# A change to a kernel

A Trainium2 kernel in raw Bass. Each change is traced through the code before it is run; then its result is given, and at the end why.

## The inputs

From the reference program:

~~~python
kernel_name = 'mk_adaln_ffn_d2_seqx_r8_6ee376'
~~~

The reference program's inputs, by name, type and shape:

~~~text
x: float32 [32, 128, 128]
fside_BxS_0: float32 [32, 128]
cond_1024: float32 [32, 128]
L0_cond_coeffs: float32 [3, 3, 3]
L0_ffn_Wg: float32 [128, 8]
L0_ffn_bg: float32 [8]
L0_ffn_W1: float32 [8, 128, 256]
L0_ffn_b1: float32 [8, 256]
L0_ffn_W2: float32 [8, 256, 128]
L0_ffn_b2: float32 [8, 128]
L1_cond_Wx: float32 [128, 128]
L1_cond_Wh: float32 [128, 128]
L1_cond_b: float32 [128]
L1_ffn_ln_scale: float32 [128]
L1_ffn_ln_bias: float32 [128]
L1_ffn_gate_w: float32 [8, 128]
L1_ffn_Wg: float32 [8, 128, 256]
L1_ffn_Wu: float32 [8, 128, 256]
L1_ffn_Wd: float32 [8, 256, 128]
L1_ffn_sWg: float32 [128, 256]
L1_ffn_sWu: float32 [128, 256]
L1_ffn_sWd: float32 [256, 128]
~~~

## The kernel

This version passes the check below. Parts that the changes do not touch are left out, as marked.

~~~python
from contextlib import ExitStack
import concourse.bass as bass
from concourse import mybir
ALU = mybir.AluOpType
ACT = mybir.ActivationFunctionType
F32 = mybir.dt.float32
F32R = mybir.dt.float32r
I32 = mybir.dt.int32
U32 = mybir.dt.uint32
AX_X = mybir.AxisListType.X
P = 128
B, T, D = 32, 128, 128
E, HID, TOPK = 8, 256, 2
NC = HID // P
STEPS = 16
BLK = STEPS * B
# ... lines 17 to 24 stand in the diff
ROW_GATE, ROW_LNS, ROW_LNB, ROW_CB, ROW_H0 = 0, 8, 9, 10, 32
SPLIT = 6
ALL_SLOTS, FULL_SLOTS = TOPK * TOK // P + E - 1, 40
assert FULL_SLOTS <= TOPK * SPLIT * BLK // P - (E - 1)
SLOTS = ALL_SLOTS, FULL_SLOTS, ALL_SLOTS - FULL_SLOTS
SHARED_SLOTS = NT
READ = 4
# ... lines 32 to 35 left out
ROW = D + 2
# ... lines 37 to 40 left out
STATE_RING, SILU_RING, ACT_RING = 4, 3, 4
CONSTS = {}
for _name, _size in (("ident", P), ("tri", P), ("ones", P), ("center", P), ("ramp", E), ("region", E), ("ids", GT * TOPK),
                     ("dest", max(LAYER_SLOTS)), ("full", TOK // P), ("upto", E * E), ("slot", max(WIDE)), ("power", NT), ("pad", ROW)):
    CONSTS[_name] = slice(sum(s.stop - s.start for s in CONSTS.values()),
                          sum(s.stop - s.start for s in CONSTS.values()) + _size)
# ... lines 47 to 56 left out
POST_AT = {"logits": 2, "one": 3, "two": 5, "gates": 8, "rows": 9, "ranks": 11, "blocks": 14, "slots": 16}
RANKS_ROW = POST_AT["ranks"] + AHEAD - SHARED_SLOTS
SCATTER_AT, PADS_AT = range(0, 2 * NT * TOPK), 32
# ... lines 60 to 63 left out
    return 2 * n
def step_col(s):
    return (s % 4) * P + (s // 4) * B
def ring_uses(place, size, count):
# ... lines 68 to 73 stand in the diff
    def __call__(self, ins):
        self.n += 1
        ins.then_inc(self.sem, 1)
        self.eng.wait_ge(self.sem, self.n)
def constant_tables():
    import numpy as np
    p, c = np.arange(P)[:, None], np.zeros((P, CONST_COLS), np.float32)
    c[:, CONSTS["ident"]] = np.eye(P)
    c[:, CONSTS["tri"]] = p < np.arange(P)
    c[:, CONSTS["ones"]] = 1.0
    c[:, CONSTS["center"]] = np.eye(P) - 1.0 / D
    c[:, CONSTS["ramp"]] = E - np.arange(E)
    c[:, CONSTS["region"]] = REGION * np.arange(E)
    t, k = np.divmod(np.arange(GT * TOPK), TOPK)
    c[:, CONSTS["ids"]] = t // NT * BLK + p * NT + t % NT + k * TOK
    c[:, CONSTS["dest"]] = TOPK * TOK + P * np.arange(max(LAYER_SLOTS)) + p
    c[:, CONSTS["full"]] = P * np.arange(TOK // P)
    c[:, CONSTS["upto"]] = np.tril(np.ones((E, E))).reshape(-1)
# ... lines 92 to 95 left out
def build(nc, consts, x, fside_BxS_0, cond_1024, L0_cond_coeffs, L0_ffn_Wg, L0_ffn_bg, L0_ffn_W1, L0_ffn_b1,
# ... lines 97 to 100 left out
    with ExitStack() as ctx:
        def sb(name, shape, dt=F32):
            return ctx.enter_context(nc.sbuf_tensor(name, shape, dt))
# ... lines 104 to 109 left out
        def carve(buf, *shapes):
            at = 0
            for shape in shapes:
                size = 1
                for s in shape:
                    size *= s
                part, at = buf[:, at:at + size], at + size
                if len(shape) == 2:
                    part = part.rearrange("p (a b) -> p a b", a=shape[0])
                elif len(shape) == 4:
                    part = part.rearrange("p (a b c d) -> p a b c d", a=shape[0], b=shape[1], c=shape[2])
                yield part
        banks = ctx.enter_context(nc.psum_tensor("banks", [P, 8, BLK], F32))
        poly_ps = [banks[:, k, :] for k in (0, 1, 2, 3, 5)]
        turn_x_ps, bank_c, bank_b = banks[:, 6, :], banks[:, 4, :], banks[:, 7, :]
        param_ps, logit_ps = bank_b[:, 2 * P:3 * P], bank_b[:, P:2 * P]
# ... lines 126 to 138 left out
        wgate0, gate_b0 = sb("wgate0", [P, E]), sb("gate_b0", [P, E])
        gate_b1, wgate1, wgate1c = sb("gate_b1", [P, E]), sb("wgate1", [P, E]), sb("wgate1c", [P, E])
        prow, pcol, lnb_tile = sb("prow", [P, P]), sb("pcol", [P, P]), sb("lnb_tile", [P, P])
        const_sb = sb("const_sb", [P, CONST_COLS])
        const = {k: const_sb[:, s] for k, s in CONSTS.items()}
        ident = const["ident"]
        coef, xpow = sb("coef", [96, 9]), sb("xpow", [96, D])
        ypow, scond, delta = sb("ypow", [96, 2, T]), sb("scond", [96, 3, T]), sb("delta", [96, B])
        hT, base = sb("hT", [P, (NB + 1) * BLK]), sb("base", [P, NB, BLK])
        parts_buf = sb("parts", [P, NB * TOPK * BLK])
        parts = parts_buf.rearrange("p (n k t) -> p n k t", n=NB, k=TOPK)
        sfac_buf, xT, hrow0 = carve(parts_buf, (3, BLK), (2, BLK), (2, GT, TOPK, ROW))
        sfac = sfac_buf[0:96, :, :]
        stream = sb("stream", [P, 3 * BLK])
        x1T, zt, z = (stream[:, k * BLK:(k + 1) * BLK] for k in range(3))
        hrow1, silu_out, gated, work = carve(first_w, (3, NT, TOPK, ROW), (2, BLK), (2, BLK), (1, 3 * BLK))
# ... lines 155 to 157 left out
        state_hi, state_lo = sb("state_hi", [P, STATE_RING, P], F32R), sb("state_lo", [P, STATE_RING, P], F32R)
        rt = {k: sb("rt_" + k, [P, GT, E]) for k in ("logit", "score", "one1", "d2", "two", "mask", "rank", "pick0", "pick1")}
        rt.update({k: sb("rt_" + k, [P, GT, E + 1]) for k in ("d", "th", "num", "den", "e")})
        rs = {k: sb("rs_" + k, [P, GT]) for k in ("m1", "s1", "s2", "sum", "top", "den", "inv")}
        picks = rt["pick0"], rt["pick1"]
        unused = sb("unused", [P, 1])
# ... lines 164 to 172 stand in the diff
        over, used = sb("over", [P, E]), sb("used", [P, E + 1])
        counts, ends, blocks = sb("counts", [P, E]), sb("ends", [P, E]), sb("blocks", [P, E])
        tables = [sb(f"table{k}", [P, PADS_AT_COL[k] + E], I32) for k in range(3)]
        rows = [next(carve(buf, (ROWS_RING, ROW))) for buf in (hT[:, BLK:], wgu)]
        silu_row, act_row, act_col = (sb(name, [P, size, HID]) for name, size in (
            ("silu_row", SILU_RING), ("act_row", ACT_RING), ("act_col", ACT_RING)))
        y_row, = carve(stream, (OUT_RING, D))
        y_dest = sb("y_dest", [P, OUT_RING], U32)
        state0 = sb("state0", [P, STATE_RING, P])
# ... lines 182 to 188 left out
        (x_turned, x_copied, poly_ready, poly_taken, z_ready, z_turned, z_copied, logits_ready) = [
            sem(s) for s in ("x_turned", "x_copied", "poly_ready", "poly_taken", "z_ready", "z_turned", "z_copied", "logits_ready")]
        rank_ready, rank_taken = by_layer("rank_ready"), by_layer("rank_taken")
        d_ready, th_ready, chosen_ready, gates_ready, pos_ready = [
            by_layer(s) for s in ("d_ready", "th_ready", "chosen_ready", "gates_ready", "pos_ready")]
# ... lines 194 to 196 left out
        scattered = [[[sem(f"scattered{k}{q}{pick}") for pick in range(TOPK)] for q in range(2 + k)] for k in range(2)]
# ... lines 198 to 203 left out
            by_layer(s) for s in ("turned", "state_ready", "up_ready", "slot_act", "act_turned", "act_copied", "result_ready", "y_ready")]
        one_added, summed = sem("one_added"), sem("summed")
        rows_in = [sem(f"rows_in{s}") for s in range(ROWS_RING)]
# ... lines 207 to 212 stand in the diff
            return layer and {SPLIT - 1: 1, NB - 1: 2}.get(n)
        def table_values(eng, d, at, count, most):
            return nc.values_load_multi_w_load_instructions(
                tables[d][0:1, bass.ds(at, count)], engines=[eng.engine], min_val=0, max_val=most,
                skip_runtime_bounds_check_because="the vector engine clamped the table's values")[1]
        def shared(w, part, c):
            return w[:, part * HID + c * P:part * HID + (c + 1) * P]
        x_quarters = x.rearrange("b (n q r) d -> q b n (r d)", n=NB, q=4)
        y_quarters = out.rearrange("b (n q r) d -> q b n (r d)", n=NB, q=4)
        result_rows = [r[0:TOPK * TOK, :].rearrange("(k n p r) d -> n p k (r d)", k=TOPK, n=NB, r=NT) for r in results]
        block = ctx.enter_context(nc.Block())
        @block.sync
        def _(sp):
            def load_x(first, blocks):
                for q in range(4):
                    sp.dma_start(base[q * B:(q + 1) * B, first:first + blocks, :], x_quarters[q][:, first:first + blocks, :]).then_inc(
                        x_in[first], 16)
            def finish_regions(d):
                sp.wait_ge(ends_ready[d], 1)
                for row in table_values(sp, d, PADS_AT_COL[d], E, PAD_ROWS - P):
                    sp.dma_start(regions[min(d, 1)][bass.ds(row, P), :], const["pad"]).then_inc(pads_done[d], 16)
            def slot_rows(d, middle=lambda: None):
                layer, start = min(d, 1), SLOTS[1] if d == 2 else 0
                sp.wait_ge(table_ready[d], 1)
                for j in range(SLOTS[d]):
# ... lines 238 to 247 stand in the diff
                    if r >= ROWS_RING:
                        sp.wait_ge(y_ready[layer], layer * SHARED_SLOTS + r - ROWS_RING + 1)
                    s = r % ROWS_RING
# ... lines 251 to 253 left out
            def results_landed(layer, count):
                for s in range(OUT_RING):
                    sp.wait_ge(results_out[s], 16 * (earlier(layer, s, OUT_RING) + ring_uses(s, OUT_RING, count)))
            def load_parts(n):
                sp.dma_start(parts[:, n, :, :], result_rows[1][n]).then_inc(parts1_in[n], 16)
            def load_weights():
                sp.dma_start(w1.rearrange("p (e h) -> p e h", e=E), L0_ffn_W1.rearrange("e d h -> d e h")).then_inc(w1_in, 16)
                for c in range(NC):
                    sp.dma_start(w2.rearrange("p (e c d) -> p e c d", c=NC, d=D)[:, :, c, :],
# ... lines 263 to 284 left out
            sp.dma_start(gate_b0[:, :], L0_ffn_bg.rearrange("(o e) -> o e", o=1).partition_broadcast(P).squeeze(1)).then_inc(small_in, 16)
# ... lines 286 to 290 left out
            for layer, d in ((0, 0), (1, 2)):
                sp.dma_start(regions[layer][PAD_ROWS:PAD_ROWS + P, :], const["pad"]).then_inc(pads_done[d], 16)
# ... lines 293 to 296 left out
            with sp.Fori(1, NB) as n:
                sp.wait_ge(parts0_in, 16 * n)
                sp.dma_start(parts[:, bass.ds(n, 1), :, :].squeeze(1), result_rows[0][bass.ds(n, 1)].squeeze(0)).then_inc(parts0_in, 16)
# ... lines 300 to 311 left out
        def _(pool):
            pool.memset(prow[:, :], 0.0).then_inc(cleared, 1)
            def factor(n, c):
                if n:
                    pool.wait_ge(poly_ready, 3 * n - c)
                src = scond[:, c, n * STEPS:(n + 1) * STEPS].rearrange("p (q r) -> p r q", q=4)
                pool.tensor_tensor(
                    sfac[:, c, :].rearrange("p (r q b) -> p r q b", r=4, q=4),
                    src.unsqueeze(3).to_broadcast([96, 4, 4, B]),
                    delta[:, :].unsqueeze(1).unsqueeze(1).to_broadcast([96, 4, 4, B]),
# ... lines 322 to 338 stand in the diff
            def scatter1(m):
                n, i = divmod(m, NT * TOPK)
                if i == 0:
                    pool.wait_ge(b_free, b_use(n) + 1)
                    pool.wait_ge(pos_ready[1], n + 1)
                    pool.sem_inc(scatter_go, 1)
                if n < SPLIT:
                    pool.wait_ge(h_done, scatter_step(m) + 1)
                send(1, n, *divmod(i, TOPK))
            def inv_std(n):
                pool.wait_ge(var_ready, n + 1)
                pool.tensor_tensor(rstd[:, :], var[:, :], const["power"], ALU.pow).then_inc(rstd_ready, 1)
# ... lines 351 to 353 left out
            def send_result(layer, r):
                s = r % OUT_RING
                pool.wait_ge(y_ready[layer], layer * SHARED_SLOTS + r + 1)
# ... lines 357 to 363 stand in the diff
                scatter0(g)
            for r in range(LAYER_SLOTS[0]):
                send_result(0, r)
# ... lines 367 to 371 left out
            for i in range(1, NB):
# ... lines 373 to 375 left out
                while m < SPLIT * NT * TOPK and scatter_step(m) < STEPS * (i + 1) + VAR_STEP:
# ... lines 377 to 379 left out
            for r in range(LAYER_SLOTS[1]):
                if r in SCATTER_AT:
                    scatter1(SPLIT * NT * TOPK + SCATTER_AT.index(r))
                send_result(1, r)
        @block.scalar
        def _(act):
            for a in range(3):
                act.dma_start(ypow[a * B:(a + 1) * B, 0, :], cond_1024).then_inc(cond_in, 16)
            for a in range(3):
                act.dma_start(coef[a * B:(a + 1) * B, :],
                              L0_cond_coeffs[a].rearrange("b c -> (b c)").unsqueeze(0).to_broadcast([B, 9])).then_inc(cond_in, 16)
# ... lines 391 to 394 left out
            def copy_x(n):
                act.wait_ge(x_turned, n + 1)
                if n >= 2:
# ... lines 398 to 415 stand in the diff
                cols_e = slice(e * 2 * HID, (e + 1) * 2 * HID)
                nc.scalar.copy(wgu_hi[:, cols_e], wgu[:, cols_e]).then_inc(wgu_cast, 1)
            def copy_turned0(j):
# ... lines 419 to 421 left out
                nc.scalar.copy(state0[:, j % STATE_RING, :], turned_ps[:, j % 2, 0:P]).then_inc(state_ready[0], 1)
# ... lines 423 to 427 left out
            def copy_act(layer, j):
# ... lines 429 to 431 left out
                nc.scalar.copy(act_col[:, j % ACT_RING, :], act_turned_ps[:, j % 2, 0:HID]).then_inc(act_copied[layer], 1)
# ... lines 433 to 448 left out
            def copy_x1(n):
                act.wait_ge(x1_turned, n + 1)
                nc.scalar.copy(x1T, bank_c).then_inc(x1_copied, 1)
            def copy_rows(n, p, k):
                if k == 0:
                    act.wait_ge(b_ready, b_use(n) + 1)
                    if n >= 3:
                        for pick in range(TOPK):
                            act.wait_ge(scattered[1][n % 3][pick], 16 * NT * (n // 3))
                ins = nc.scalar.copy(hrow1[:, n % 3, :, k, 0:D], bank_b.rearrange("p (t d) -> p t d", t=NT))
                if k == TOPK - 1:
                    ins.then_inc(b_free, 1)
# ... lines 461 to 479 left out
            def round_turned(r):
# ... lines 481 to 485 left out
                nc.scalar.copy(state_hi[:, r % STATE_RING, :], turned_ps[:, r % 2, 0:P]).then_inc(high_ready, 1)
# ... lines 487 to 491 left out
            def slots1():
                last, lag, count = NB - 1, ACT_LAG[1], SHARED_SLOTS + LAYER_SLOTS[1]
                for k in range(TOPK):
# ... lines 495 to 502 left out
                    if q == POST_AT["two"]:
                        router_tanh(1, last)
                for q in range(count - lag, count):
# ... lines 506 to 519 stand in the diff
                for n in nexts:
# ... lines 521 to 528 stand in the diff
            load_tables(ACT.Silu)
            copy_x1(0)
            for i in range(NB):
                stream_body(i, i % 2)
# ... lines 533 to 538 left out
        def _(dve):
            link = Chain(dve, dve_chain)
            def per_tile(v, n):
                return v[:, 0:n].unsqueeze(2).to_broadcast([P, n, E])
            def per_expert(v, n):
                return v[:, :].unsqueeze(1).to_broadcast([P, n, E])
            def factor(n, c):
                dve.wait_ge(poly_ready, 3 * n - c)
                src = scond[:, c, n * STEPS:(n + 1) * STEPS].rearrange("p (q r) -> p r q", q=4)
                dve.tensor_tensor(
                    sfac[:, c, :].rearrange("p (r q b) -> p r q b", r=4, q=4),
                    src.unsqueeze(3).to_broadcast([96, 4, 4, B]),
                    delta[:, :].unsqueeze(1).unsqueeze(1).to_broadcast([96, 4, 4, B]),
                    ALU.mult).then_inc(sfac_ready, 1)
            def factors(n):
                for c in (2, 1, 0):
                    factor(n, c)
            def condition(n):
                xb = xT[:, n % 2, :]
                dve.wait_ge(x_copied, n + 1)
                p2, p1, p0 = (poly_ps[(3 * n + k) % len(poly_ps)] for k in range(3))
                dve.wait_ge(poly_ready, 3 * n + 1)
                dve.tensor_tensor(zt, p2, xb, ALU.mult).then_inc(poly_taken, 1)
                dve.wait_ge(poly_ready, 3 * n + 2)
                dve.wait_ge(poly_taken, 2 * n + 1)
                dve.tensor_tensor(zt, p1, zt, ALU.add).then_inc(poly_taken, 1)
                dve.wait_ge(poly_taken, 2 * n + 2)
                link(dve.tensor_tensor(zt, zt, xb, ALU.mult))
                dve.wait_ge(poly_ready, 3 * n + 3)
                if n:
                    dve.wait_ge(logits_ready, n)
# ... lines 570 to 578 stand in the diff
                    ins = dve.bn_stats(stats[:, t, :], hrow1[:, n % 3, t, 0, 0:D])
                link(ins)
                for t in range(NT):
                    ins = dve.bn_aggr(moments[:, t, :], stats[:, t, :])
                link(ins)
                dve.tensor_scalar(var[:, :], moments[:, :, 1:2].squeeze(2), LN_EPS, None, ALU.add).then_inc(var_ready, 1)
            def logits1(n):
                use = b_use(n) + 1
                dve.wait_ge(b_ready, use + 1)
                dve.wait_ge(rstd_ready, n + 1)
                logit = rt["logit"][:, 0:NT, :]
                dve.tensor_tensor(logit, bank_b[:, 0:NT * E].rearrange("p (t e) -> p t e", e=E),
                                  per_tile(rstd, NT), ALU.mult).then_inc(b_free, 1)
# ... lines 592 to 598 stand in the diff
                link(dve.tensor_tensor(d, logit, per_tile(rs["m1"], tiles), ALU.subtract))
                link(dve.scalar_tensor_tensor(out=score, in0=d, scalar=0.0, in1=per_expert(const["ramp"], tiles), op0=ALU.is_ge, op1=ALU.mult))
                link(dve.tensor_reduce(rs["s1"][:, 0:tiles], score, AX_X, ALU.max))
                link(dve.tensor_tensor(one1, score, per_tile(rs["s1"], tiles), ALU.is_equal))
                link(dve.scalar_tensor_tensor(out=d2, in0=one1, scalar=NEG, in1=d, op0=ALU.mult, op1=ALU.add))
# ... lines 604 to 610 stand in the diff
                link(dve.tensor_reduce(rs["s2"][:, 0:tiles], score, AX_X, ALU.max))
                link(dve.tensor_tensor(two, score, per_tile(rs["s2"], tiles), ALU.is_equal))
                mask = rt["mask"]
                if layer == 0:
                    dve.tensor_tensor(mask[:, 0:tiles, :], one1, two, ALU.add).then_inc(chosen_ready[0], 1)
                else:
                    link(dve.tensor_tensor(mask[:, 0:tiles, :], one1, two, ALU.add))
                    now, after = before[n % 2], before[1 - n % 2]
                    for t in range(NT - 1):
                        link(dve.tensor_tensor(now[:, t + 1, :], now[:, t, :], mask[:, t, :], ALU.add))
                    dve.tensor_tensor(after[:, 0, :], now[:, NT - 1, :], mask[:, NT - 1, :], ALU.add).then_inc(chosen_ready[1], 1)
                    dve.wait_ge(chosen_ready[1], n + 1)
            def choose(layer, n):
# ... lines 624 to 630 stand in the diff
                link(dve.tensor_scalar(den, th, -1.0, 1.0, ALU.mult, ALU.add))
                dve.reciprocal(den, den)
                link(dve.tensor_scalar(num, th, 1.0, None, ALU.add))
                link(dve.tensor_tensor(e, num, den, ALU.mult))
                dve.tensor_scalar(rs["top"][:, 0:tiles], e2, 1.0, None, ALU.add)
                link(dve.tensor_reduce(rs["sum"][:, 0:tiles], rt["e"][:, 0:tiles, 0:E], AX_X, ALU.add))
                link(dve.scalar_tensor_tensor(out=rs["den"][:, 0:tiles], in0=rs["sum"][:, 0:tiles], scalar=(EPS0, EPS1)[layer],
# ... lines 638 to 659 stand in the diff
                                  per_expert(const["region"], tiles), ALU.add).then_inc(rank_taken[layer], 1)
                d = counted_after(layer, n)
                if d:
                    dve.tensor_scalar(counts[:, :], count_ps[d], 1.0 - P if d == 1 else 0.0, None, ALU.add).then_inc(count_taken, 1)
                    dve.wait_ge(count_taken, d)
                if layer == 0:
                    link(dve.tensor_reduce(new_choices[:, :], rt["mask"][:, 0:tiles, :].rearrange("p t e -> p e t"), AX_X, ALU.add))
                dve.wait_ge(rank_taken[layer], n + 1)
                for k, chosen in enumerate(("one1", "two")):
                    ins = dve.tensor_tensor(picks[k][:, 0:tiles, :], rank, rt[chosen][:, 0:tiles, :], ALU.mult)
                link(ins)
                if layer == 0 and n < NG - 1:
                    dve.tensor_tensor(choices[:, :], choices[:, :], new_choices[:, :], ALU.add)
# ... lines 673 to 679 stand in the diff
                    link(dve.tensor_copy(counts[:, :], count_ps[0]))
                link(dve.tensor_tensor(ends[:, :], counts[:, :], const["region"], ALU.add))
                dve.tensor_copy(tables[d][:, PADS_AT_COL[d]:], ends[:, :]).then_inc(ends_ready[d], 1)
                dve.wait_ge(ends_ready[d], 1)
            def find_blocks(d):
                by_full = [P, E, TOK // P]
                filled, upto_v, _, _ = temporaries(d)
                link(dve.tensor_tensor(filled[:, :, :], counts[:, :].unsqueeze(2).to_broadcast(by_full),
                                       const["full"].unsqueeze(1).to_broadcast(by_full), ALU.is_gt))
                link(dve.tensor_reduce(blocks[:, :], filled[:, :, :], AX_X, ALU.add))
                if d == 2:
                    link(dve.tensor_tensor(blocks[:, :], blocks[:, :], used[:, 0:E], ALU.subtract))
                link(dve.tensor_tensor(upto_v[:, :, :], blocks[:, :].unsqueeze(1).to_broadcast([P, E, E]),
                                       const["upto"].rearrange("p (a b) -> p a b", a=E), ALU.mult))
                link(dve.tensor_reduce(ends[:, :], upto_v[:, :, :], AX_X, ALU.add))
                if d == 1:
                    link(dve.tensor_scalar(over[:, :], ends[:, :], -float(FULL_SLOTS), 0.0, ALU.add, ALU.max))
                    link(dve.tensor_tensor(used[:, 0:E], blocks[:, :], over[:, :], ALU.subtract))
                    link(dve.tensor_scalar(used[:, 0:E], used[:, 0:E], 0.0, None, ALU.max))
                if d == 2:
                    link(dve.tensor_tensor(blocks[:, :], blocks[:, :], used[:, 0:E], ALU.add))
                    link(dve.tensor_tensor(blocks[:, :], blocks[:, :], used[:, 1:E + 1], ALU.subtract))
            def make_table(d):
                by_slot = [P, WIDE[d], E]
                _, _, passed, per_slot = temporaries(d)
# ... lines 705 to 725 left out
            def gate_result(layer, r, e=None):
# ... lines 727 to 736 left out
                dve.tensor_scalar(y, result, gate, None, ALU.mult).then_inc(y_ready[layer], 1)
# ... lines 738 to 757 left out
            def multiply(n, c):
# ... lines 759 to 763 left out
                dve.tensor_tensor(gated[:, c, :], silu_out[:, c, :], pair_ps[:, 1, :], ALU.mult).then_inc(prod_done, 1)
# ... lines 765 to 796 left out
            def multiply_slot(q):
# ... lines 798 to 800 left out
                dve.tensor_tensor(act_row[:, q % ACT_RING, :], silu_row[:, q % SILU_RING, :], up_ps[:, q % 2, HID:2 * HID],
                                  ALU.mult).then_inc(slot_act[1], 1)
            def add_shared_slot(q):
                dve.wait_ge(result_ready[1], q + 1)
                tile = base[:, NB - 1, q * P:(q + 1) * P]
                dve.tensor_tensor(tile, result_ps[:, q % 2, 0:D], tile, ALU.add).then_inc(y_ready[1], 1)
# ... lines 807 to 846 left out
            dve.memset(choices[:, :], 0.0)
# ... lines 848 to 850 left out
            link(dve.tensor_tensor(ypow[:, 1, :], ypow[:, 0, :], ypow[:, 0, :], ALU.mult))
            dve.tensor_tensor(xpow[64:96, :], xpow[64:96, :], xpow[64:96, :], ALU.mult)
            for c in range(3):
                link(dve.tensor_scalar(scond[:, c, :], ypow[:, 0, :], coef[:, 3 + c:4 + c], coef[:, c:c + 1], ALU.mult, ALU.add))
            for c in range(3):
                link(dve.scalar_tensor_tensor(out=scond[:, c, :], in0=ypow[:, 1, :], scalar=coef[:, 6 + c:7 + c],
                                              in1=scond[:, c, :], op0=ALU.mult, op1=ALU.add))
            dve.wait_ge(consts_in, 16)
            for g in range(3):
# ... lines 860 to 886 stand in the diff
            dve.wait_ge(gate1_ready, 1)
            dve.tensor_copy(gate_b1[:, :], gate1_ps[:, 0:E])
            dve.tensor_copy(wgate1c[:, :], gate1_ps[:, E:2 * E]).then_inc(gate1_taken, 1)
            for e in range(E):
                dve.wait_ge(wgu_cast, e + 1)
                cols_e = slice(e * 2 * HID, (e + 1) * 2 * HID)
# ... lines 893 to 903 left out
        def _(pe):
            def mm(dst, w, v, start=True, stop=True, **kw):
                return nc.tensor.matmul(dst, w, v, start=start, stop=stop, **kw)
            def turn(bank, tiles, ready):
                for t, tile in enumerate(tiles):
                    ins = nc.tensor.transpose(bank[:, t * P:(t + 1) * P], tile, ident)
                ins.then_inc(ready, 1)
            def turn_x(n):
                pe.wait_ge(x_in[load_of(n)], 4 * 16)
                if n:
                    pe.wait_ge(x_copied, n)
                turn(turn_x_ps, [base[:, n, t * P:(t + 1) * P] for t in range(NT)], x_turned)
            def polynomial(n):
                for c in (2, 1, 0):
                    pe.wait_ge(sfac_ready, 3 * n + 3 - c)
                    k = 3 * n + 2 - c
                    if k >= len(poly_ps):
                        last, power = divmod(k - len(poly_ps), 3)
                        pe.wait_ge(*((z_ready, last + 1) if power == 2 else (poly_taken, 2 * last + power + 1)))
                    mm(poly_ps[k % len(poly_ps)], xpow[:, :], sfac[:, c, :]).then_inc(poly_ready, 1)
            def rows_and_logits(n):
                pe.wait_ge(z_ready, n + 1)
# ... lines 926 to 948 stand in the diff
                pe.wait_ge(chosen_ready[1], n + 1)
                if n < NB - 1:
                    pe.wait_ge(rank_taken[1], n)
                    pe.wait_ge(x1_copied, min(n + 2 if n < SPLIT - 1 else n + 3, NB))
                if n == SPLIT:
                    pe.wait_ge(count_taken, 1)
                mm(dst, const["tri"], rt["mask"][:, 0:NT, :].rearrange("p t e -> p (t e)"), stop=False, skip_group_check=True)
                if d:
                    mm(count_ps[d], const["ones"], before[1 - n % 2][:, 0, :], start=False, skip_group_check=True)
# ... lines 958 to 964 stand in the diff
                s = r % ROWS_RING
                pe.wait_ge(rows_in[s], 16 * (earlier(layer, s, ROWS_RING) + r // ROWS_RING + 1))
                if r >= 2:
# ... lines 968 to 973 left out
                nc.tensor.transpose(turned_ps[:, r % 2, 0:P], rows[layer][:, s, 0:D], ident).then_inc(turned[layer], 1)
            def hidden_slot(j, e):
# ... lines 976 to 978 left out
                mm(up_ps[:, j % 2, 0:HID], state0[:, j % STATE_RING, :], w1[:, bass.ds(e * HID, HID)]).then_inc(up_ready[0], 1)
            def gate_and_up(q, e):
# ... lines 981 to 985 left out
                mm(up_ps[:, q % 2, :], state_hi[:, s, :], wgu_hi[:, expert], stop=False)
                mm(up_ps[:, q % 2, :], state_hi[:, s, :], wgu_lo[:, expert], start=False, stop=False)
                mm(up_ps[:, q % 2, :], state_lo[:, s, :], wgu_hi[:, expert], start=False).then_inc(up_ready[1], 1)
            def shared_gate_and_up(q):
# ... lines 990 to 993 left out
                mm(up_ps[:, q % 2, :], hT[:, hcols(NB - 1, q * P, P)], sw_raw[:, 0:2 * HID]).then_inc(up_ready[1], 1)
# ... lines 995 to 1001 left out
            def slot_down(layer, j, w, at):
# ... lines 1003 to 1007 left out
                for c in range(NC):
                    ins = mm(result_ps[:, j % 2, 0:D], act_col[:, j % ACT_RING, c * P:(c + 1) * P],
                             w[:, bass.ds(at + c * P, P)], start=(c == 0), stop=(c == NC - 1))
                ins.then_inc(result_ready[layer], 1)
# ... lines 1012 to 1071 left out
            def rnn_step(n, p, s):
                pe.wait_ge(h_done, STEPS * n + s + 1)
                prev = hT[:, hcols(n, step_col(s - 1), B)] if s else hT[:, hcols(n - 1, step_col(STEPS - 1), B)]
                mm(rnn_ps[:, p, step_col(s):step_col(s) + B], wh[:, :], prev, start=False, stop=True,
                   skip_group_check=True).then_inc(rnn_ready, 1)
# ... lines 1077 to 1081 left out
            def logits1(n, tiles):
                if tiles[0] == 0:
                    pe.wait_ge(b_free, b_use(n) + 1)
                for t in tiles:
                    ins = mm(bank_b[:, t * E:(t + 1) * E], hT[:, hcols(n, t * P, P)], wgate1c[:, :])
                if tiles[-1] == NT - 1:
                    ins.then_inc(b_ready, 1)
            def pair(n, c, part, k):
                w = NC * n + c
                if k == 0 and w:
                    pe.wait_ge((silu_done, prod_done)[part], w)
                off = k * BLK // 2
                ins = mm(pair_ps[:, part, off:off + BLK // 2], shared(sw_raw, part, c), hT[:, hcols(n, off, BLK // 2)])
                if k:
                    ins.then_inc(pair_ready, 1)
            def down1(n, p, c, tiles):
# ... lines 1098 to 1101 left out
                for t in tiles:
                    tile = slice(t * P, (t + 1) * P)
                    ins = mm(acc[:, p, tile], gated[:, c, tile], shared(sw_raw, 2, c), start=(c == 0 and t == 0),
                             stop=(c == NC - 1), skip_group_check=True)
                if tiles[-1] == NT - 1:
                    ins.then_inc(down1_done, 1)
# ... lines 1108 to 1111 left out
            def stream_body(i, p):
                post, ahead = i > 0, i + 1 < NB
                for s in range(STEPS):
# ... lines 1115 to 1119 left out
                    if 2 <= i <= SPLIT and s == RANKS_AT:
                        ranks1(i - 2)
                    if post:
                        for c in range(NC):
                            for part in range(2):
                                if s in PAIR_AT[c][part]:
                                    pair(i - 1, c, part, PAIR_AT[c][part].index(s))
                        if s in LOGIT1_AT:
                            k = LOGIT1_AT.index(s)
# ... lines 1129 to 1133 left out
                    if ahead:
                        if s == TURN_X1_AT:
                            turn_back(i + 1)
                        if s in XP_AT:
                            rnn_input(i + 1, 1 - p, XP_AT.index(s))
                    if i >= SPLIT and s == LAST_RANKS_AT:
                        ranks1(i - 1)
            pe.wait_ge(consts_in, 16)
# ... lines 1142 to 1165 stand in the diff
            mm(gate1_ps[:, E:2 * E], const["center"], wgate1[:, :]).then_inc(gate1_ready, 1)
            pe.wait_ge(rank_taken[0], NG)
            pe.wait_ge(table_ready[0], 1)
            pe.wait_ge(w1_in, 16)
# ... lines 1170 to 1172 left out
            for _ in range(GAP_FILL[0]):
# ... lines 1174 to 1179 left out
            for s in range(OUT_RING):
                pe.wait_ge(results_out[s], 16 * ring_uses(s, OUT_RING, SLOTS[0]))
            for _ in range(GAP_FILL[1]):
# ... lines 1183 to 1207 left out
~~~

## The check

Each version is built for the chip and then run in the instruction-level simulator with its race detector on. The run must end, and the outputs must be finite and agree with the reference within bounds. A version can fail by a data race, a semaphore race, a deadlock, NaN or inf, wrong values, a read of memory that it has not written, or a refusal by the build. The simulator fills memory that was never written with NaN and refuses most reads of bytes that still belong to an earlier tile. The race detector takes semaphore waits and drains, with what follows from them, as order. Queue order serves between TensorE's matmuls and transposes, except in the row-tile case below; on another engine it does not order a compute instruction's write after an earlier compute instruction's read, whatever the distance. It also counts as data races, when nothing orders them, two engines on one PSUM bank and 32-partition quadrant, reads included; two matmuls from different row tiles of one tiling mode into one bank and quadrant; and two Pool instructions in which different Q7 cores both read or both write the same 16 partitions, the cores being counted from each operand's start partition. A wait on an engine's compute instruction covers its earlier compute instructions. Most reads of SBUF or PSUM bytes last written under another tensor's name are refused, padding included.

## Change 1, to the kernel above

~~~diff
--- before.py
+++ after.py
@@ -17,8 +17,10 @@
 TOK = T * B
 NB = TOK // BLK
 NT = BLK // P
-GROUP = 2
-NG, GT = NB // GROUP, GROUP * NT
+GROUPS = (0,), (1, 2), (3, 4), (5, 6), (7,)
+NG, GT = len(GROUPS), max(len(g) for g in GROUPS) * NT
+EARLY = 2
+WARM = 4, 5
 TEMP = 5.0
 EPS0, EPS1, LN_EPS = 1e-9, 1e-5, 1e-5
 NEG = -3.0e38
@@ -68,6 +70,12 @@
     return (count - place + size - 1) // size
 def earlier(layer, place, size):
     return ring_uses(place, size, LAYER_SLOTS[0]) if layer else 0
+def group_of(n):
+    return next((g, blocks.index(n)) for g, blocks in enumerate(GROUPS) if n in blocks)
+def tiles_of(layer, n):
+    return NT if layer else len(GROUPS[n]) * NT
+def tiles_on(layer, q, n):
+    return sum(tiles_of(layer, m) for m in range(n) if m % (2 + layer) == q)
 class Chain:
     def __init__(self, eng, sem):
         self.eng, self.sem, self.n = eng, sem, 0
@@ -164,9 +172,8 @@
         stats, moments = sb("stats", [P, NT, 6]), sb("moments", [P, NT, 2])
         var, rstd = sb("var", [P, NT]), sb("rstd", [P, NT])
         hrows = [hrow0, hrow1]
-        tiles_of = GT, NT
-        ids = [sb(f"ids{k}", [P, tiles_of[k], TOPK]) for k in range(2)]
-        poss = [[sb(f"pos{k}{q}", [P, tiles_of[k], TOPK], U32) for q in range(2 + k)] for k in range(2)]
+        ids = [sb(f"ids{k}", [P, (GT, NT)[k], TOPK]) for k in range(2)]
+        poss = [[sb(f"pos{k}{q}", [P, (GT, NT)[k], TOPK], U32) for q in range(2 + k)] for k in range(2)]
         pos_f = sb("pos_f", [P, GT, TOPK])
         choices, new_choices = sb("choices", [P, E]), sb("new_choices", [P, E])
         before = [sb(f"before{q}", [P, NT, E]) for q in range(2)]
@@ -207,6 +214,8 @@
         results_out = [sem(f"results_out{s}") for s in range(OUT_RING)]
         parts1_in = [sem(f"parts1_in{n}") for n in range(NB)]
         dve_chain, scatter_go = sem("dve_chain"), sem("scatter_go")
+        def next_blocks(g):
+            return GROUPS[g + 1] if g + 1 < NG else ()
         def hcols(n, off=0, size=BLK):
             return bass.ds((n + 1) * BLK + off, size)
         def counted_after(layer, n):
@@ -238,10 +247,10 @@
                     if j % READ == 0:
                         first_rows = table_values(sp, d, ROWS_AT_COL[d] + j, READ, PAD_ROWS)
                     if j == 0:
-                        blocks_sent = SPLIT if d == 1 else NB
+                        sent_until = (NG, SPLIT, NB)[d]
                         for q, sent in enumerate(scattered[layer]):
                             for pick in range(TOPK):
-                                sp.wait_ge(sent[pick], 16 * NT * ring_uses(q, 2 + layer, blocks_sent))
+                                sp.wait_ge(sent[pick], 16 * tiles_on(layer, q, sent_until))
                         if d != 1:
                             sp.wait_ge(pads_done[d], 16 * (E + 1))
                     r = start + j
@@ -322,17 +331,18 @@
                     ALU.mult).then_inc(sfac_ready, 1)
             def send(layer, n, t, k):
                 ring = 2 + layer
-                q, sent = n % ring, tiles_of[layer] * (n // ring) + t
+                q = n % ring
+                sent = tiles_on(layer, q, n) + t
                 if t:
                     pool.wait_ge(scattered[layer][q][k], 16 * sent)
                 pool.indirect_dma_start(regions[layer], bass.IndirectOffsetOnAxis(ap=poss[layer][q][:, t, k:k + 1], axis=0),
                                         hrows[layer][:, q, t, k, :], None).then_inc(scattered[layer][q][k], 16)
             def scatter0(g):
-                pool.wait_ge(z_copied, GROUP * (g + 1))
+                pool.wait_ge(z_copied, GROUPS[g][-1] + 1)
                 pool.wait_ge(pos_ready[0], g + 1)
                 pool.sem_inc(scatter_go, 1)
-                for t in range(GT):
-                    if t == GT - 1 and g == NG - 1:
+                for t in range(tiles_of(0, g)):
+                    if t == tiles_of(0, g) - 1 and g == NG - 1:
                         pool.sem_inc(nearly_sent, 1)
                     for k in range(TOPK):
                         send(0, g, t, k)
@@ -357,7 +367,7 @@
                 pool.indirect_dma_start(results[layer], bass.IndirectOffsetOnAxis(ap=y_dest[:, s:s + 1], axis=0),
                                         y_row[:, s, :], None).then_inc(results_out[s], 16)
             pool.wait_ge(scond_ready, 1)
-            for n in range(GROUP):
+            for n in range(EARLY):
                 for c in (2, 1, 0):
                     factor(n, c)
             for g in range(NG):
@@ -398,18 +408,18 @@
                     act.wait_ge(z_ready, n - 1)
                 nc.scalar.copy(xT[:, n % 2, :], turn_x_ps).then_inc(x_copied, 1)
             def copy_z(n):
-                g, half = divmod(n, GROUP)
+                g, part = group_of(n)
                 act.wait_ge(z_turned, n + 1)
-                if g >= 2 and half == 0:
+                if g >= 2 and part == 0:
                     for pick in range(TOPK):
-                        act.wait_ge(scattered[0][g % 2][pick], 16 * GT * (g // 2))
+                        act.wait_ge(scattered[0][g % 2][pick], 16 * tiles_on(0, g % 2, g))
                 src = bank_c.rearrange("p (t d) -> p t d", t=NT)
                 for k in range(TOPK):
-                    ins = nc.scalar.copy(hrow0[:, g % 2, half * NT:(half + 1) * NT, k, 0:D], src)
+                    ins = nc.scalar.copy(hrow0[:, g % 2, part * NT:(part + 1) * NT, k, 0:D], src)
                 ins.then_inc(z_copied, 1)
             def router_tanh(layer, n):
                 act.wait_ge(d_ready[layer], n + 1)
-                part = slice(0, tiles_of[layer])
+                part = slice(0, tiles_of(layer, n))
                 nc.scalar.activation(rt["th"][:, part, :], rt["d"][:, part, :], ACT.Tanh,
                                      scale=0.5 / (TEMP if layer == 0 else 1.0)).then_inc(th_ready[layer], 1)
             def cast_wgu(e):
@@ -506,14 +516,15 @@
                     copy_act(1, q)
             act.wait_ge(params_turned, 1)
             nc.scalar.copy(pcol[:, :], param_ps[:, 0:P]).then_inc(pcol_copied, 1)
-            copy_x(0)
-            copy_x(1)
-            copy_z(0)
-            copy_z(1)
+            for n in range(EARLY):
+                copy_x(n)
+            for n in GROUPS[0]:
+                copy_z(n)
             for g in range(NG):
-                nexts = range(GROUP * (g + 1), min(GROUP * (g + 2), NB))
+                nexts = next_blocks(g)
                 for n in nexts[:1]:
-                    copy_x(n)
+                    if n >= EARLY:
+                        copy_x(n)
                 router_tanh(0, g)
                 for n in nexts[1:]:
                     copy_x(n)
@@ -521,8 +532,8 @@
                     copy_z(n)
                 if g == 1:
                     act.wait_ge(wgu_in, 32)
-                if g >= NG // 2:
-                    for e in range(E // 2 * (g - NG // 2), E // 2 * (g - NG // 2 + 1)):
+                if g >= NG - 2:
+                    for e in range(E // 2 * (g - NG + 2), E // 2 * (g - NG + 3)):
                         cast_wgu(e)
             load_tables(ACT.Gelu)
             slots0()
@@ -570,9 +581,10 @@
                 dve.tensor_tensor(z, p0, zt, ALU.add).then_inc(z_ready, 1)
                 dve.wait_ge(z_ready, n + 1)
             def logits0(g):
-                dve.wait_ge(logits_ready, GROUP * (g + 1))
-                link(dve.tensor_tensor(rt["logit"][:, :, :], logit_ps[:, 0:GT * E].rearrange("p (t e) -> p t e", e=E),
-                                       per_expert(gate_b0, GT), ALU.add))
+                dve.wait_ge(logits_ready, GROUPS[g][-1] + 1)
+                tiles = tiles_of(0, g)
+                link(dve.tensor_tensor(rt["logit"][:, 0:tiles, :], logit_ps[:, 0:tiles * E].rearrange("p (t e) -> p t e", e=E),
+                                       per_expert(gate_b0, tiles), ALU.add))
             def variance1(n, p):
                 dve.wait_ge(b_free, b_use(n) + 1)
                 for t in range(NT):
@@ -592,7 +604,7 @@
                 dve.wait_ge(b_free, use + 1)
                 link(dve.tensor_tensor(logit, logit, per_expert(gate_b1, NT), ALU.add))
             def choose_one(layer, n):
-                tiles = tiles_of[layer]
+                tiles = tiles_of(layer, n)
                 logit, score, one1, d2 = (rt[k][:, 0:tiles, :] for k in ("logit", "score", "one1", "d2"))
                 d, m2 = rt["d"][:, 0:tiles, 0:E], rt["d"][:, 0:tiles, E:E + 1].squeeze(2)
                 link(dve.tensor_reduce(rs["m1"][:, 0:tiles], logit, AX_X, ALU.max))
@@ -604,7 +616,7 @@
                 dve.tensor_reduce(m2, d2, AX_X, ALU.max).then_inc(d_ready[layer], 1)
                 dve.wait_ge(d_ready[layer], n + 1)
             def choose_two(layer, n):
-                tiles = tiles_of[layer]
+                tiles = tiles_of(layer, n)
                 score, one1, d2, two = (rt[k][:, 0:tiles, :] for k in ("score", "one1", "d2", "two"))
                 link(dve.tensor_tensor(score, d2, rt["d"][:, 0:tiles, E:E + 1].to_broadcast([P, tiles, E]), ALU.is_equal))
                 link(dve.tensor_tensor(score, score, per_expert(const["ramp"], tiles), ALU.mult))
@@ -624,7 +636,7 @@
                 choose_one(layer, n)
                 choose_two(layer, n)
             def gate_values(layer, n):
-                tiles = tiles_of[layer]
+                tiles = tiles_of(layer, n)
                 th, num, den, e = (rt[k][:, 0:tiles, :] for k in ("th", "num", "den", "e"))
                 e2 = rt["e"][:, 0:tiles, E:E + 1].squeeze(2)
                 dve.wait_ge(th_ready[layer], n + 1)
@@ -638,22 +650,22 @@
                                               in1=rs["top"][:, 0:tiles], op0=ALU.mult, op1=ALU.add))
                 link(dve.reciprocal(rs["inv"][:, 0:tiles], rs["den"][:, 0:tiles]))
             def gate_rows(layer, n, q):
-                tiles = tiles_of[layer]
+                tiles = tiles_of(layer, n)
                 e2, hrow = rt["e"][:, 0:tiles, E:E + 1].squeeze(2), hrows[layer][:, q, :, :, :]
                 ring = 2 + layer
                 if n >= ring:
                     for pick in range(TOPK):
-                        dve.wait_ge(scattered[layer][q][pick], 16 * tiles * (n // ring))
-                dve.tensor_copy(hrow[:, :, 0, D:D + 1].squeeze(2), rs["inv"][:, 0:tiles])
-                dve.tensor_tensor(hrow[:, :, 1, D:D + 1].squeeze(2), e2, rs["inv"][:, 0:tiles], ALU.mult)
-                link(dve.tensor_copy(hrow[:, :, :, D + 1:D + 2].squeeze(3), ids[layer][:, :, :]))
+                        dve.wait_ge(scattered[layer][q][pick], 16 * tiles_on(layer, q, n))
+                dve.tensor_copy(hrow[:, 0:tiles, 0, D:D + 1].squeeze(2), rs["inv"][:, 0:tiles])
+                dve.tensor_tensor(hrow[:, 0:tiles, 1, D:D + 1].squeeze(2), e2, rs["inv"][:, 0:tiles], ALU.mult)
+                link(dve.tensor_copy(hrow[:, 0:tiles, :, D + 1:D + 2].squeeze(3), ids[layer][:, 0:tiles, :]))
                 dve.tensor_scalar(ids[layer][:, :, :], ids[layer][:, :, :], float(tiles * P), None, ALU.add).then_inc(gates_ready[layer], 1)
                 dve.wait_ge(gates_ready[layer], n + 1)
             def gates(layer, n, q):
                 gate_values(layer, n)
                 gate_rows(layer, n, q)
             def positions(layer, n, q):
-                tiles = tiles_of[layer]
+                tiles = tiles_of(layer, n)
                 rank = rt["rank"][:, 0:tiles, :]
                 dve.wait_ge(rank_ready[layer], n + 1)
                 dve.tensor_tensor(rank, rank_ps(layer, n)[:, 0:tiles * E].rearrange("p (t e) -> p t e", e=E),
@@ -673,7 +685,7 @@
                 for k in range(TOPK):
                     ins = dve.tensor_reduce(pos_f[:, 0:tiles, k:k + 1].squeeze(2), picks[k][:, 0:tiles, :], AX_X, ALU.add)
                 link(ins)
-                dve.tensor_copy(poss[layer][q][:, :, :], pos_f[:, 0:tiles, :]).then_inc(pos_ready[layer], 1)
+                dve.tensor_copy(poss[layer][q][:, 0:tiles, :], pos_f[:, 0:tiles, :]).then_inc(pos_ready[layer], 1)
             def find_ends(d):
                 if d == 0:
                     dve.wait_ge(counted, 1)
@@ -860,27 +872,29 @@
                 ins = dve.tensor_copy(delta[32 * g:32 * g + 32, :], const_sb[32 * g:32 * g + 32, 32 * g:32 * g + 32])
             ins.then_inc(scond_ready, 1)
             for layer in range(2):
-                size = tiles_of[layer] * TOPK
+                size = (GT, NT)[layer] * TOPK
                 dve.tensor_copy(ids[layer][:, :, :].rearrange("p t k -> p (t k)"), const["ids"][:, 0:size])
             dve.wait_ge(pcol_copied, 1)
             dve.tensor_copy(hT[:, step_col(STEPS - 1):step_col(STEPS - 1) + B], pcol[:, ROW_H0:ROW_H0 + B]).then_inc(h_done, 1)
             dve.tensor_scalar(wgate1[:, :], pcol[:, ROW_GATE:ROW_GATE + E], pcol[:, ROW_LNS:ROW_LNS + 1], None, ALU.mult)
             dve.tensor_scalar(lnb_tile[:, :], const["ones"], pcol[:, ROW_LNB:ROW_LNB + 1], None, ALU.mult).then_inc(pcol_ready, 1)
-            for n in range(GROUP):
+            for n in range(EARLY):
                 condition(n)
             dve.wait_ge(small_in, 2 * 16)
             for g in range(NG):
-                nexts = range(GROUP * (g + 1), min(GROUP * (g + 2), NB))
+                nexts = next_blocks(g)
                 for n in nexts[:1]:
-                    factors(n)
+                    if n >= EARLY:
+                        factors(n)
                 logits0(g)
                 choose(0, g)
+                gates(0, g, g % 2)
+                positions(0, g, g % 2)
                 for n in nexts[1:]:
                     factors(n)
-                gates(0, g, g % 2)
-                positions(0, g, g % 2)
                 for n in nexts:
-                    condition(n)
+                    if n >= EARLY:
+                        condition(n)
             find_ends(0)
             find_blocks(0)
             make_table(0)
@@ -926,23 +940,25 @@
                 if n:
                     pe.wait_ge(z_copied, n)
                 turn(bank_c, [z[:, t * P:(t + 1) * P] for t in range(NT)], z_turned)
-                if n and n % GROUP == 0:
-                    pe.wait_ge(d_ready[0], n // GROUP)
+                g, part = group_of(n)
+                if g and part == 0:
+                    pe.wait_ge(d_ready[0], g)
                 for t in range(NT):
-                    at = (n % GROUP * NT + t) * E
+                    at = (part * NT + t) * E
                     ins = mm(logit_ps[:, at:at + E], z[:, t * P:(t + 1) * P], wgate0[:, :])
                 ins.then_inc(logits_ready, 1)
             def ranks0(g):
-                dst = bank_b[:, 0:GT * E]
-                mask = rt["mask"][:, :, :].rearrange("p t e -> p (t e)")
+                tiles = tiles_of(0, g)
+                dst = bank_b[:, 0:tiles * E]
+                mask = rt["mask"][:, 0:tiles, :].rearrange("p t e -> p (t e)")
                 pe.wait_ge(chosen_ready[0], g + 1)
                 if g:
                     pe.wait_ge(rank_taken[0], g)
                 mm(dst, const["tri"], mask, stop=False, skip_group_check=True)
-                mm(dst.rearrange("p (t e) -> p t e", e=E), const["ones"], choices[:, :].unsqueeze(1).to_broadcast([P, GT, E]),
+                mm(dst.rearrange("p (t e) -> p t e", e=E), const["ones"], choices[:, :].unsqueeze(1).to_broadcast([P, tiles, E]),
                    start=False, stop=False, skip_group_check=True)
-                for t in range(1, GT):
-                    ins = mm(dst[:, t * E:], const["ones"], mask[:, 0:(GT - t) * E], start=False, stop=(t == GT - 1), skip_group_check=True)
+                for t in range(1, tiles):
+                    ins = mm(dst[:, t * E:], const["ones"], mask[:, 0:(tiles - t) * E], start=False, stop=(t == tiles - 1), skip_group_check=True)
                 ins.then_inc(rank_ready[0], 1)
             def ranks1(n):
                 dst, d = rank_ps(1, n)[:, 0:NT * E], counted_after(1, n)
@@ -958,7 +974,7 @@
                 mm(dst, const["ones"], before[n % 2][:, :, :].rearrange("p t e -> p (t e)"),
                    start=False, skip_group_check=True).then_inc(rank_ready[1], 1)
             def count0():
-                for t in range(GT):
+                for t in range(tiles_of(0, NG - 1)):
                     mm(count_ps[0], const["ones"], rt["mask"][:, t, :], start=(t == 0), stop=False, skip_group_check=True)
                 mm(count_ps[0], const["ones"], choices[:, :], start=False, skip_group_check=True).then_inc(counted, 1)
             def turn_rows(layer, r):
@@ -1142,24 +1158,33 @@
             turn_x(0)
             pe.wait_ge(params_in, 5 * 16)
             nc.tensor.transpose(param_ps[:, 0:P], prow[:, :], ident).then_inc(params_turned, 1)
+            for _ in range(WARM[0]):
+                mm(poly_ps[-1][:, 0:P], ident, ident)
             turn_x(1)
-            polynomial(0)
-            polynomial(1)
+            for _ in range(WARM[1]):
+                mm(poly_ps[-1][:, 0:P], ident, ident)
+            for n in range(EARLY):
+                polynomial(n)
             pe.wait_ge(pcol_copied, 1)
             pe.wait_ge(small_in, 2 * 16)
-            rows_and_logits(0)
-            rows_and_logits(1)
+            for n in GROUPS[0]:
+                rows_and_logits(n)
             for g in range(NG):
-                nexts = range(GROUP * (g + 1), min(GROUP * (g + 2), NB))
+                nexts = next_blocks(g)
                 for n in nexts[:1]:
-                    turn_x(n)
-                    polynomial(n)
+                    if n >= EARLY:
+                        turn_x(n)
+                        polynomial(n)
+                for n in nexts:
+                    if n < EARLY:
+                        rows_and_logits(n)
                 ranks0(g)
                 for n in nexts[1:]:
                     turn_x(n)
                     polynomial(n)
                 for n in nexts:
-                    rows_and_logits(n)
+                    if n >= EARLY:
+                        rows_and_logits(n)
             count0()
             pe.wait_ge(pcol_ready, 1)
             mm(gate1_ps[:, 0:E], lnb_tile[:, :], pcol[:, ROW_GATE:ROW_GATE + E])
~~~

### Trace

1. Hunks in order.
- Constants: five `GROUPS`, `NG` 4 to 5, `GT` = 2*4 = 8 as before, `EARLY`, `WARM`.
- Helpers `group_of`, `tiles_of(layer, n)`, `tiles_on`.
- Buffers `ids`, `poss`: same shapes.
- `next_blocks`.
- SP: wait on `scattered` totals.
- Pool: `send`, `scatter0`, early factors.
- ACT: `copy_z`, `router_tanh`, copy order, cast trips.
- DVE: `logits0`, tile counts, `gate_rows`, `positions`, `ids` fill; gates and positions move ahead of `factors(nexts[1:])`.
- PE: `rows_and_logits`, `ranks0`, `count0`, nine warm matmuls into bank 5, and block 1's rows move into trip g=0 before `ranks0(0)`.

2. Values of the helpers. Group tiles are 4, 8, 8, 8, 4, total 32. Ring 0 holds g=0,2,4 (4+8+4 = 16 tiles); ring 1 holds g=1,3 (16). SP waits 16*16 = 256 per pick on each, the same as the old 16*4*4. For d=1, `tiles_on(1, q, 6)` gives 8,8,8, and for d=2 12,12,8, matching `NT * ring_uses`.

3. Are the scatter waits exact? g=0 sends t=0..3, with waits 16, 32, 48 and an end of 64. `copy_z(3)` (g=2, part 0) and `gate_rows(0, 2)` wait 16*4 = 64. g=2 starts with sent=4, and its t=1 waits 80. `copy_z(5)` waits 128 on ring 1. `copy_z(7)` waits 192 on ring 0. Can a later increment meet an earlier wait? g=2's first send follows `z_copied` 5 and `pos_ready` 3, both behind the waits for 64. For g=4 the gates are 8 and 5, again behind the waits for 192. Each value is reached by exactly one set of increments.

4. Token ids. `const["ids"]` gives tile t the base t//4*512. After g=0, `float(tiles * P)` adds 512, so g=1 covers blocks 1 and 2. Then 1024 is added each time: bases 1536, 2560, 3584. The last is block 7. The update runs over all 8 tiles, so tiles 4..7 are correct although g=0 did not send them. Layer 1 adds 512 as before.

5. Short group contents. In g=0, `copy_z(0)` fills hrow0 tiles 0..3, `gate_rows` fills columns D and D+1 of `0:tiles`, and `poss[0][0][:, 0:4]` is written; the sends read t=0..3 only. `logits0(0)` reads 4*E = 32 columns, which `rows_and_logits(0)` wrote. The tanh reads `rt["d"][:, 0:4, :]`, both halves of which `choose_one` wrote. Nothing unwritten is read.

6. `ranks0(0)`: 32 columns. The tri matmul with start, choices broadcast to 4 tiles, then t=1,2,3 with widths 24, 16, 8, stop at t=3. `positions` reads 32 columns. `choices` accumulates for n<4, and `count0` adds the last group's 4 mask tiles plus `choices`. All 32 tiles are counted once.

7. Order of z. `condition(1)` writes z only after `dve.wait_ge(logits_ready, n)` with n=1, which PE posts in `rows_and_logits(0)` before its loop. `condition(2)` waits for 2, posted by `rows_and_logits(1)` in trip 0. z therefore still holds block 1 when it is read.

8. Does moving `rows_and_logits(1)` before `ranks0(0)` deadlock? It waits `z_ready` 2 (early condition), `z_copied` 1 (ACT's `copy_z(0)`, before its loop) and `d_ready[0]` 1. DVE posts the last in `choose_one(0, 0)`, which needs only `logits_ready` 1. Then `ranks0(0)` waits `chosen_ready[0]` 1. DVE reaches `positions(0, 0)` with `th_ready` 1 from ACT, whose `copy_x(1)` was already done. ACT next sits in `copy_x(2)` for `x_turned` 3; PE's `turn_x(2)` needs `x_copied` 2. No cycle.

9. Bank 7 holds the logits at columns 128 on and the ranks at 0 on. Can PE write it while DVE reads it? Logits of block 1 follow `d_ready` 1, hence the read in `logits0(0)`. DVE next reads the bank after `rank_ready` 1, which PE posts after those logits and ranks. Block 2's logits have part=1 and no `d_ready` wait, so what orders them after DVE's rank read? `pe.wait_ge(z_ready, n + 1)` = 3 comes from `condition(2)`, which DVE runs after `positions(0, 0)` with its `rank_taken` wait. Ordered.

10. The start of `ranks0(0)` now falls while block 1's logits await their read. By the Trainium skill's PSUM page, a starting matmul clears the bits of the whole bank in its quadrants, not data. The logits are complete single matmuls with no later accumulation, so their values stand. Block 2's logits clear the ranks' bits only after the ranks are finished and read.

11. Middle trip g=1, nexts (3,4). `polynomial(3)`, k=9,10,11, waits `poly_taken` 4, `z_ready` 2, `poly_taken` 5: `condition(2)` ended in trip 0. `polynomial(4)`, k=12..14, needs `sfac_ready` from `factors(4)`, now after `positions(0, 1)`. That needs `ranks0(1)`, which PE issues before `polynomial(4)`. k=14 waits `poly_taken` 7 from `condition(3)`, which needs `x_copied` 4, `poly_ready` 10..12 and `logits_ready` 3. DVE then waits `logits_ready` 4, which PE posts after finishing `polynomial(4)`. The chain moves.

12. Last trips. g=3 has nexts (7,): `polynomial(7)` waits at most `poly_taken` 13, from `condition(6)` in g=2. `copy_x(7)` waits `z_ready` 6. g=4 has none; `logits0(4)` waits 8, given by `rows_and_logits(7)`. ACT casts experts 0..3 at g=3 and 4..7 at g=4. `nearly_sent` fires once, at t=3.

13. DVE reordering. The mask written by an unwaited instruction is next read on DVE in `positions`, after `rank_ready`, which PE posts after waiting `chosen_ready`. After `positions`, `pos_f` is still being read by the copy to `poss`; the waits in `condition` and the chain cover it before the next group's write. `poss` reuse is behind the `scattered` waits in `gate_rows`. `sfac` writes wait `poly_ready` 3n-c.

14. Warm matmuls: `poly_ps[-1]` is bank 5, 128 fp32 columns, operands `ident` [128,128] in SBUF, loaded under `pe.wait_ge(consts_in, 16)`. The output is legal. The next printed writer is k=4 of `polynomial(1)`, on the same engine with a start; matmuls complete in order by the tensor engine page. DVE first reads bank 5 after `poly_ready` 5. Nothing reads the warm output.

15. Left-out lines (`b_use`, `rank_ps`) could mention removed names; the printed lines show none remaining.

16. No fault found. The riskiest new access is the write of block 1's and 2's logits in bank 7 around `ranks0(0)`, closed by `pe.wait_ge(d_ready[0], g)` and the `z_ready` wait. The version is expected to pass.

Verdict before the run: it passes the check (chance of passing: 88 in 100).

### Result

The version passed the check. It also gave the right result on a Trainium2 chip.

## Why change 1 passed

A near version failed with a data race:

~~~text
PsumBankConflict: PSUM bank conflict (core 0): DVE READ(banks) and the earlier PE WRITE(banks) both use PSUM bank 7, partitions 0-31, and nothing orders them: the earlier instruction is PE instruction #45 and engine DVE is only synchronized with PE instructions through #37.
Prior Instruction I-8488 :  PE Matmult out=[dt.float32@banks_set+3736:[[4096, 128], [1, 8]]] in=[dt.float32@wgate0_set:[[8, 128], [1, 8]], dt.float32@stream_set+1408:[[1536, 128], [1, 128]]] start_tensor_calc=True stop_tensor_calc=True tile_size=(128, 128) tile_position=(0, 0)  update:S[logits_ready]++1
[cut]
~~~

From that version to this one:

~~~diff
--- before.py
+++ after.py
@@ -1176,8 +1176,8 @@
                         turn_x(n)
                         polynomial(n)
-                ranks0(g)
                 for n in nexts:
                     if n < EARLY:
                         rows_and_logits(n)
+                ranks0(g)
                 for n in nexts[1:]:
                     turn_x(n)
~~~

The easiest place to break is bank 7 in trip g=0. It holds the logits through `logit_ps` and the ranks through `bank_b[:, 0:tiles * E]`. Block 1 is now in the second group but is conditioned early, so `rows_and_logits(1)` passes on `z_ready` 2, `z_copied` 1 and `d_ready[0]` 1. None of these covers the rank read in `positions(0, 0)`.

Here the loop `if n < EARLY: rows_and_logits(n)` stands before `ranks0(g)`. Matmuls complete in program order (tensor engine page), so `dve.wait_ge(rank_ready[layer], n + 1)` also covers those logits. `pe.wait_ge(d_ready[0], g)` keeps them behind the read in `logits0(0)`.

The near version issues `ranks0(g)` first. DVE can then read the ranks while PE writes the logits, the pair the message reports on bank 7. Offset 3736 is 7*512 + 128 + 24, and stream offset 1408 is 2*512 + 384: tile t=3 of a part-0 block. That is likely block 1, with the read in `positions(0, 0)`.

The rule is in the check and the PSUM page: bank and quadrant count, not address, so columns 0 and 128 on do not separate the two.

The trace in hindsight. The forecast was right. Step 9 decided it: DVE next reads bank 7 "after `rank_ready` 1, which PE posts after those logits and ranks", which is the order the near version lacks. Step 8 showed that the order causes no deadlock. Step 16 names the `d_ready` and `z_ready` waits as the closing lines and leaves out the placement before `ranks0(g)`, which step 9 had. Step 15 left unseen lines open (`b_use`, `rank_ps`); the build and the passing run settle that no removed name breaks them.

To carry over. When regrouping lets a TensorE write into a shared PSUM bank run early, list each read of that bank by another engine, at any column, and check that the semaphore the reader waits on is posted after the write, or that the write waits for the read.
